# Attention pipeline of the fused layer: whole-tile PSUM evacuations, and a simpler per-step order of mixing, value products and output projection

A Trainium2 kernel in Tile, reviewed for correctness before it was run.

## The reference

~~~python
import numpy as np
import jax
import jax.numpy as jnp
def _softmax(x, axis=-1):
    return jax.nn.softmax(x, axis=axis)
def _gelu(x):
    return jax.nn.gelu(x, approximate=True)
def _silu(x):
    return jax.nn.silu(x)
def _sigmoid(x):
    return jax.nn.sigmoid(x)
def _layernorm(x, axis=-1, eps=1e-05):
    m = jnp.mean(x, axis=axis, keepdims=True)
    v = jnp.var(x, axis=axis, keepdims=True)
    return (x - m) / jnp.sqrt(v + eps)
def _scatter_add(tgt, idx, src, axis=0):
    return tgt.at[idx].add(src)
def _segment_sum(src, seg, n):
    return jax.ops.segment_sum(src, seg, n)
kernel_name = 'mk_seq_postln_d1_jaxref_r4_bf6818'
def setup_inputs(seed: int=0):
    np.random.seed(seed)
    _w = jnp.asarray
    def _L0_attn_setup():
        import jax, jax.numpy as jnp
        import numpy as np
        DIM = 256
        HEADS = 16
        HEAD_DIM = DIM // HEADS
        SCALE = HEAD_DIM ** (-0.5)
        def apply_rope(x, theta=10000.0):
            n, d = (x.shape[2], x.shape[3])
            seq = jnp.arange(n, dtype=jnp.float32)
            inv = 1.0 / theta ** (jnp.arange(0, d, 2, dtype=jnp.float32) / d)
            freqs = seq[:, None] * inv[None, :]
            cos = jnp.cos(freqs)[None, None]
            sin = jnp.sin(freqs)[None, None]
            x1, x2 = jnp.split(x, 2, axis=-1)
            return jnp.concatenate([x1 * cos - x2 * sin, x1 * sin + x2 * cos], axis=-1)
        key = jax.random.key(seed)
        ks = jax.random.split(key, 7)
        s = DIM ** (-0.5)
        return {'x': jax.random.normal(ks[0], (2, 512, DIM), dtype=jnp.float32), 'Wqkv': jax.random.normal(ks[1], (3 * DIM, DIM), dtype=jnp.float32) * s, 'bqkv': jax.random.normal(ks[2], (3 * DIM,), dtype=jnp.float32) * 0.02, 'Wpre': jax.random.normal(ks[3], (HEADS, HEADS), dtype=jnp.float32) * HEADS ** (-0.5), 'Wpost': jax.random.normal(ks[4], (HEADS, HEADS), dtype=jnp.float32) * HEADS ** (-0.5), 'Wout': jax.random.normal(ks[5], (DIM, DIM), dtype=jnp.float32) * s, 'bout': jax.random.normal(ks[6], (DIM,), dtype=jnp.float32) * 0.02}
    _L0_attn_in = _L0_attn_setup()
    def _L0_ffn_setup():
        import jax, jax.numpy as jnp
        import numpy as np
        LN_EPS = 1e-05
        NORM_EPS = 1e-12
        def _layernorm(x, gamma, beta):
            mu = x.mean(axis=-1, keepdims=True)
            var = ((x - mu) ** 2).mean(axis=-1, keepdims=True)
            return (x - mu) * jax.lax.rsqrt(var + LN_EPS) * gamma + beta
        def _l2norm(x, axis):
            n = jnp.sqrt((x ** 2).sum(axis=axis, keepdims=True))
            return x / jnp.maximum(n, NORM_EPS)
        key = jax.random.key(seed)
        ks = jax.random.split(key, 4)
        B, N, D, E, S, H = (64, 64, 256, 16, 16, 64)
        x = jax.random.normal(ks[0], (B, N, D), dtype=jnp.float32)
        mu = jax.random.normal(ks[1], (D, E, S), dtype=jnp.float32) / np.sqrt(D)
        w1 = jax.random.normal(ks[2], (E, D, H), dtype=jnp.float32) * np.sqrt(2.0 / D)
        w2 = jax.random.normal(ks[3], (E, H, D), dtype=jnp.float32) * np.sqrt(2.0 / (H + D))
        return {'x': x, 'ln_gamma': jnp.ones((D,), jnp.float32), 'ln_beta': jnp.zeros((D,), jnp.float32), 'mu': mu, 'scale': jnp.ones((1,), jnp.float32), 'w1': w1, 'b1': jnp.zeros((E, H), jnp.float32), 'w2': w2, 'b2': jnp.zeros((E, D), jnp.float32)}
    _L0_ffn_in = _L0_ffn_setup()
    _d = {'L0_attn_x': _L0_attn_in['x'], 'L0_attn_Wqkv': _L0_attn_in['Wqkv'], 'L0_attn_bqkv': _L0_attn_in['bqkv'], 'L0_attn_Wpre': _L0_attn_in['Wpre'], 'L0_attn_Wpost': _L0_attn_in['Wpost'], 'L0_attn_Wout': _L0_attn_in['Wout'], 'L0_attn_bout': _L0_attn_in['bout'], 'L0_ffn_ln_gamma': _L0_ffn_in['ln_gamma'], 'L0_ffn_ln_beta': _L0_ffn_in['ln_beta'], 'L0_ffn_mu': _L0_ffn_in['mu'], 'L0_ffn_scale': _L0_ffn_in['scale'], 'L0_ffn_w1': _L0_ffn_in['w1'], 'L0_ffn_b1': _L0_ffn_in['b1'], 'L0_ffn_w2': _L0_ffn_in['w2'], 'L0_ffn_b2': _L0_ffn_in['b2']}
    _x0 = _d['L0_attn_x']
    _d['L0_attn_x'] = jax.random.normal(jax.random.fold_in(jax.random.key(seed), 1), (4, 2048, 256), dtype=_x0.dtype)
    del _x0
    return _d
def reference(L0_attn_x, L0_attn_Wqkv, L0_attn_bqkv, L0_attn_Wpre, L0_attn_Wpost, L0_attn_Wout, L0_attn_bout, L0_ffn_ln_gamma, L0_ffn_ln_beta, L0_ffn_mu, L0_ffn_scale, L0_ffn_w1, L0_ffn_b1, L0_ffn_w2, L0_ffn_b2):
    def _L0_attn_ref(x, Wqkv, bqkv, Wpre, Wpost, Wout, bout):
        import jax, jax.numpy as jnp
        import numpy as np
        DIM = 256
        HEADS = 16
        HEAD_DIM = DIM // HEADS
        SCALE = HEAD_DIM ** (-0.5)
        def apply_rope(x, theta=10000.0):
            n, d = (x.shape[2], x.shape[3])
            seq = jnp.arange(n, dtype=jnp.float32)
            inv = 1.0 / theta ** (jnp.arange(0, d, 2, dtype=jnp.float32) / d)
            freqs = seq[:, None] * inv[None, :]
            cos = jnp.cos(freqs)[None, None]
            sin = jnp.sin(freqs)[None, None]
            x1, x2 = jnp.split(x, 2, axis=-1)
            return jnp.concatenate([x1 * cos - x2 * sin, x1 * sin + x2 * cos], axis=-1)
        b, n, _ = x.shape
        qkv = x @ Wqkv.T + bqkv
        q, k, v = jnp.split(qkv, 3, axis=-1)
        reshape = lambda t: t.reshape(b, n, HEADS, HEAD_DIM).transpose(0, 2, 1, 3)
        q, k, v = (reshape(q), reshape(k), reshape(v))
        q = apply_rope(q)
        k = apply_rope(k)
        logits = jnp.einsum('bhid,bhjd->bhij', q, k) * SCALE
        logits = jnp.einsum('bhij,gh->bgij', logits, Wpre)
        attn = jax.nn.softmax(logits, axis=-1)
        attn = jnp.einsum('bhij,gh->bgij', attn, Wpost)
        out = jnp.einsum('bhij,bhjd->bhid', attn, v)
        out = out.transpose(0, 2, 1, 3).reshape(b, n, DIM)
        return out @ Wout.T + bout
    def _L0_ffn_ref(x, ln_gamma, ln_beta, mu, scale, w1, b1, w2, b2):
        import jax, jax.numpy as jnp
        import numpy as np
        LN_EPS = 1e-05
        NORM_EPS = 1e-12
        def _layernorm(x, gamma, beta):
            mu = x.mean(axis=-1, keepdims=True)
            var = ((x - mu) ** 2).mean(axis=-1, keepdims=True)
            return (x - mu) * jax.lax.rsqrt(var + LN_EPS) * gamma + beta
        def _l2norm(x, axis):
            n = jnp.sqrt((x ** 2).sum(axis=axis, keepdims=True))
            return x / jnp.maximum(n, NORM_EPS)
        B, N, D = x.shape
        _, E, S = mu.shape
        xn = _layernorm(x, ln_gamma, ln_beta)
        x_unit = _l2norm(xn, axis=-1)
        mu_unit = _l2norm(mu, axis=0)
        logits = jnp.einsum('bnd,des->bnes', x_unit * scale, mu_unit)
        dispatch = jax.nn.softmax(logits, axis=1)
        combine = jax.nn.softmax(logits.reshape(B, N, E * S), axis=-1).reshape(B, N, E, S)
        slot_in = jnp.einsum('bnd,bnes->besd', xn, dispatch)
        h = jax.nn.gelu(jnp.einsum('besd,edh->besh', slot_in, w1) + b1[None, :, None, :], approximate=False)
        slot_out = jnp.einsum('besh,ehd->besd', h, w2) + b2[None, :, None, :]
        out = jnp.einsum('besd,bnes->bnd', slot_out, combine)
        return out
    x = L0_attn_x
    x = _layernorm(x + _L0_attn_ref(x, L0_attn_Wqkv, L0_attn_bqkv, L0_attn_Wpre, L0_attn_Wpost, L0_attn_Wout, L0_attn_bout), axis=-1)
    x = _layernorm(x + _L0_ffn_ref(x, L0_ffn_ln_gamma, L0_ffn_ln_beta, L0_ffn_mu, L0_ffn_scale, L0_ffn_w1, L0_ffn_b1, L0_ffn_w2, L0_ffn_b2), axis=-1)
    return x
_drawn_inputs = setup_inputs
def setup_inputs(seed=0):
    import zlib
    import numpy as np
    out = dict(_drawn_inputs(seed))
    spreads = {'L0_ffn_ln_gamma': (1.0, 0.6),
     'L0_ffn_ln_beta': (0.0, 0.726),
     'L0_ffn_b1': (0.0, 0.8),
     'L0_ffn_b2': (0.0, 0.318)}
    factors = {'L0_attn_bqkv': 3.563,
     'L0_attn_bout': 2.7,
     'L0_ffn_mu': 8.0,
     'L0_ffn_w1': 4.74,
     'L0_ffn_w2': 3.887}
    for name, (base, spread) in spreads.items():
        noise = np.random.default_rng([zlib.crc32(name.encode()), seed]).standard_normal(out[name].shape)
        drawn = base * np.exp(spread * noise) if base else spread * noise
        out[name] = jnp.asarray(drawn.astype(out[name].dtype))
    for name, factor in factors.items():
        out[name] = (out[name] * factor).astype(out[name].dtype)
    return out
~~~

## The kernel before

This version passed the check below.

~~~python
from contextlib import ExitStack
import numpy as np
import concourse.bass as bass
import concourse.tile as tile
from concourse import mybir
from concourse.bass import ts
from concourse.masks import make_identity
from concourse._compat import with_exitstack
F32 = mybir.dt.float32
AF = mybir.ActivationFunctionType
ALU = mybir.AluOpType
AX = mybir.AxisListType
P = 128
HEADS = 16
HEAD_DIM = 16
SCALE = HEAD_DIM ** -0.5
LN_EPS = 1e-5
NORM_EPS = 1e-12
@with_exitstack
def kernel_body(
    ctx: ExitStack,
    tc: tile.TileContext,
    x: bass.AP,
    wqkvT: bass.AP,
    bqkv: bass.AP,
    wpre: bass.AP,
    wpost: bass.AP,
    woutT: bass.AP,
    bout: bass.AP,
    gamma: bass.AP,
    beta: bass.AP,
    mu: bass.AP,
    scale: bass.AP,
    w1: bass.AP,
    b1: bass.AP,
    w2: bass.AP,
    b2: bass.AP,
    rope: bass.AP,
    out: bass.AP,
):
    nc = tc.nc
    B, N, D = x.shape
    NT = N // P
    KC = D // P
    HD = HEAD_DIM
    HH = HD // 2
    ES = mu.shape[1]
    E, _, H = w1.shape
    S = ES // E
    NP = E // 2
    HALF = N // 2
    IB = P // HEADS
    GI = 64
    HC = HEADS // KC
    ROWS = 12
    HP = HEADS // 2
    QN = N // 4
    NB = GI // IB
    HT = NT // 2
    IQ = IB // 2
    const = ctx.enter_context(tc.tile_pool(name="const", bufs=1))
    seq = ctx.enter_context(tc.tile_pool(name="seq", bufs=1))
    work = ctx.enter_context(tc.tile_pool(name="work", bufs=2))
    small = ctx.enter_context(tc.tile_pool(name="small", bufs=4))
    def row_const(ap, n, name):
        t = const.tile([P, n], F32, tag=name, name=name)
        nc.scalar.dma_start(t, ap.partition_broadcast(P))
        return t
    wmix_sb = const.tile([P, 2 * HEADS], F32, tag="wmix", name="wmix_sb")
    nc.gpsimd.memset(wmix_sb, 0.0)
    wpre_h = wpre.rearrange("(r a d) g -> a r d g", a=2, d=HD)
    for r in range(P // HP):
        i, h = divmod(r % 4, 2)
        nc.scalar.dma_start(
            wmix_sb[r * HP : (r + 1) * HP, i * HEADS : (i + 1) * HEADS], wpre_h[h, :, 0, :]
        )
    wblk_sb = const.tile([P, HEADS, IB], F32, tag="wblk", name="wblk_sb")
    nc.gpsimd.memset(wblk_sb, 0.0)
    for i in range(IB):
        nc.scalar.dma_start(
            wblk_sb[i * HEADS : (i + 1) * HEADS, :, i], wpost.rearrange("(h g) -> h g", g=HEADS)
        )
    wquad_sb = const.tile([P, HEADS, IQ], F32, tag="wquad", name="wquad_sb")
    nc.vector.tensor_add(wquad_sb, wblk_sb[:, :, :IQ], wblk_sb[:, :, IQ:])
    wout_sb = const.tile([P, KC, D], F32, tag="wout", name="wout_sb")
    nc.scalar.dma_start(wout_sb, woutT.rearrange("(c p) n -> p c n", p=P))
    bout_sb = row_const(bout, D, "bout_sb")
    scale_sb = row_const(scale, 1, "scale_sb")
    b1_sb = const.tile([P, NP], F32, tag="b1", name="b1_sb")
    nc.scalar.dma_start(b1_sb, b1)
    ident = const.tile([P, P], F32, tag="ident", name="ident")
    make_identity(nc, ident)
    eps_sb = const.tile([P, 1], F32, tag="eps", name="eps_sb")
    nc.gpsimd.memset(eps_sb, LN_EPS)
    nc.vector.tensor_scalar_mul(wmix_sb, wmix_sb, SCALE)
    odd4 = const.tile([P, 4], F32, tag="odd4", name="odd4")
    nc.gpsimd.memset(odd4, 1.0)
    nc.gpsimd.affine_select(
        out=odd4, in_=odd4, compare_op=ALU.is_ge, fill=0.0,
        base=-HD, pattern=[[-32, 4]], channel_multiplier=1,
    )
    nc.gpsimd.affine_select(
        out=odd4, in_=odd4, compare_op=ALU.is_ge, fill=0.0,
        base=31, pattern=[[32, 4]], channel_multiplier=-1,
    )
    odd1 = const.tile([P, 1], F32, tag="odd1", name="odd1")
    nc.vector.tensor_reduce(odd1, odd4, AX.X, ALU.max)
    hmask = const.tile([P, 2], F32, tag="hmask", name="hmask")
    nc.vector.tensor_scalar(hmask[:, 0:1], odd1, -1.0, 1.0, ALU.mult, ALU.add)
    nc.vector.tensor_copy(hmask[:, 1:2], odd1)
    odd = const.tile([P, KC, GI], mybir.dt.int32, tag="odd", name="odd")
    nc.vector.tensor_copy(odd, odd1.unsqueeze(2).to_broadcast([P, KC, GI]))
    psum = {}
    def carve(room, *shapes):
        at, parts = 0, []
        for shape in shapes:
            n = int(np.prod(shape))
            part = room[:, at : at + n]
            if len(shape) == 2:
                part = part.rearrange("p (a c) -> p a c", c=shape[1])
            elif len(shape) == 3:
                part = part.rearrange("p (a c d) -> p a c d", c=shape[1], d=shape[2])
            parts.append(part)
            at += n
        return parts
    def k2(shape, name):
        return work.tile(shape, F32, tag="rows", name=name, bufs=ROWS)
    def evac(i, dst, src):
        if i % 2 == 0:
            nc.vector.tensor_copy(dst, src)
        else:
            nc.scalar.copy(dst, src)
    def exp_rows(lhs, rhs, e, name):
        halves, m2 = [], small.tile([P, 2], F32, tag="m2", name=f"m2_{name}")
        for j in range(2):
            pl = psum["l"].tile([P, HALF], F32, tag="l", name=f"l_{name}_{j}")
            for c in range(KC):
                for n0 in range(0, HALF, 512):
                    n1 = min(n0 + 512, HALF)
                    nc.tensor.matmul(
                        pl[:, n0:n1],
                        lhs[:, c, :],
                        rhs[:, c, j * HALF + n0 : j * HALF + n1],
                        start=(c == 0),
                        stop=(c == KC - 1),
                    )
            nc.vector.tensor_reduce(m2[:, j : j + 1], pl, AX.X, ALU.max, negate=True)
            halves.append(pl)
        m = small.tile([P, 1], F32, tag="m", name=f"m_{name}")
        nc.vector.tensor_tensor(m, m2[:, 0:1], m2[:, 1:2], ALU.min)
        z2 = small.tile([P, 2], F32, tag="z2", name=f"z2_{name}")
        for j, pl in enumerate(halves):
            nc.scalar.activation(
                e[:, ts(j, HALF)], pl, AF.Exp, bias=m, accum_out=z2[:, j : j + 1]
            )
        rz = small.tile([P, 1], F32, tag="rz", name=f"rz_{name}")
        nc.vector.tensor_add(rz, z2[:, 0:1], z2[:, 1:2])
        nc.vector.reciprocal(rz, rz)
        return e, rz
    def times_rows(e, v, name):
        po = psum["t"].tile([P, 512], F32, tag="t", name=f"o_{name}")
        G = 4
        def turn(g):
            pt = psum["t"].tile([P, G, P], F32, tag="t", name=f"t_{name}_{g}")
            for k in range(G):
                nc.tensor.transpose(pt[:, k, :], e[:, ts(g * G + k, P)], ident)
            et = k2([P, G, P], f"et_{name}_{g}")
            evac(g, et, pt)
            return et
        et = turn(0)
        for g in range(NT // G):
            nxt = turn(g + 1) if (g + 1) * G < NT else None
            for k in range(G):
                t = g * G + k
                nc.tensor.matmul(
                    po[:, :D], et[:, k, :], v[:, t, :], start=(t == 0), stop=(t == NT - 1)
                )
            et = nxt
        return po
    def norm_stats(src, t, st):
        nc.vector.bn_stats(st[:, t, :], src)
    def norm_finish(st, name):
        mv = small.tile([P, NT, 2], F32, tag="mv", name=f"mv_{name}", bufs=2)
        for t in range(NT):
            nc.vector.bn_aggr(mv[:, t, :], st[:, t, :])
        rstd = small.tile([P, NT], F32, tag="rstd", name=f"rstd_{name}", bufs=2)
        nc.scalar.activation(rstd, mv[:, :, 1], AF.Sqrt, bias=eps_sb)
        nc.vector.reciprocal(rstd, rstd)
        return mv, rstd
    def norm_apply(dst, src, mv, rstd, t):
        nc.vector.tensor_scalar(
            dst, src, mv[:, t, 0:1], rstd[:, t : t + 1], ALU.subtract, ALU.mult
        )
    def new_stats(name):
        return small.tile([P, NT, 6], F32, tag="st", name=f"st_{name}", bufs=2)
    def load_x(b, t, xt):
        nc.sync.dma_start(xt, x[b, ts(t, P), :])
        return xt
    def qkv(b):
        room = work.tile([P, HT * HEADS * GI], F32, tag="aT0", name=f"wq_{b}", bufs=1)
        wqkv_sb, bqkv_sb, rope_sb = carve(room, [KC, 3 * D], [3 * D], [NT, 4 * HH])
        nc.scalar.dma_start(wqkv_sb, wqkvT.rearrange("(c p) n -> p c n", p=P))
        nc.scalar.dma_start(bqkv_sb, bqkv.partition_broadcast(P))
        nc.scalar.dma_start(rope_sb, rope.rearrange("(t p) k -> p t k", p=P))
        qT = seq.tile([P, NT, KC, P], F32, tag="qT", name=f"qT_{b}")
        kT = seq.tile([P, KC, N], F32, tag="kT", name=f"kT_{b}")
        v = seq.tile([P, NT, D], F32, tag="v", name=f"v_{b}")
        def project(t):
            xt = load_x(b, t, k2([P, D], f"x_{b}_{t}"))
            px = psum["t"].tile([P, 4, P], F32, tag="t", name=f"px_{b}_{t}")
            for c in range(KC):
                nc.tensor.transpose(px[:, c, :], xt[:, ts(c, P)], ident)
            xT = k2([P, KC, P], f"xT_{b}_{t}")
            nc.scalar.copy(xT, px[:, :KC, :])
            pqk = psum["t"].tile([P, 512], F32, tag="t", name=f"pqk_{b}_{t}")
            pv = psum["t"].tile([P, 512], F32, tag="t", name=f"pv_{b}_{t}")
            for c in range(KC):
                nc.tensor.matmul(
                    pqk[:, : 2 * D], xT[:, c, :], wqkv_sb[:, c, : 2 * D],
                    start=(c == 0), stop=(c == KC - 1),
                )
            for c in range(KC):
                nc.tensor.matmul(
                    pv[:, :D], xT[:, c, :], wqkv_sb[:, c, 2 * D :],
                    start=(c == 0), stop=(c == KC - 1),
                )
            qk = k2([P, 2 * HEADS, 2, HH], f"qk_{b}_{t}")
            nc.vector.tensor_add(
                qk.rearrange("p h a d -> p (h a d)"), pqk[:, : 2 * D], bqkv_sb[:, : 2 * D]
            )
            nc.vector.tensor_add(v[:, t, :], pv[:, :D], bqkv_sb[:, 2 * D :])
            cc = rope_sb[:, t, : 2 * HH].unsqueeze(1).to_broadcast([P, 2 * HEADS, 2 * HH])
            ss = [
                rope_sb[:, t, (2 + a) * HH : (3 + a) * HH].unsqueeze(1).to_broadcast([P, 2 * HEADS, HH])
                for a in range(2)
            ]
            r = k2([P, 2 * HEADS, 2, HH], f"r_{b}_{t}")
            s = k2([P, 2 * HEADS, 2, HH], f"s_{b}_{t}")
            nc.vector.tensor_mul(
                r.rearrange("p h a d -> p h (a d)"), qk.rearrange("p h a d -> p h (a d)"), cc
            )
            for a in range(2):
                nc.gpsimd.tensor_mul(s[:, :, a, :], qk[:, :, 1 - a, :], ss[a])
            nc.vector.tensor_add(r, r, s)
            return r.rearrange("p h a d -> p (h a d)")
        def turn(t, r):
            pr = psum["t"].tile([P, 4, P], F32, tag="t", name=f"pr_{b}_{t}")
            for c in range(2 * KC):
                nc.tensor.transpose(pr[:, c, :], r[:, ts(c, P)], ident)
            nc.vector.tensor_copy(qT[:, t], pr[:, :KC, :])
            nc.scalar.copy(kT[:, :, ts(t, P)], pr[:, KC:, :])
        r = project(0)
        for t in range(NT):
            nxt = project(t + 1) if t + 1 < NT else None
            turn(t, r)
            r = nxt
        return qT, kT, v
    def attention(b, y, qT, kT, v):
        keep = tc.keep_in_program_order
        def matmul(*args, **kw):
            keep(nc.tensor.matmul(*args, **kw))
        st = new_stats(f"a{b}")
        n_pairs = N // (2 * IB)
        state = {}
        raws = {}
        def pair_of_banks(name):
            return psum["a"].tile([P, 2 * 512], F32, tag="a", name=name)
        def pair_q(n):
            qb = work.tile([P, KC, 2, 4, 2, 2, 2], F32, tag="qb", name=f"qb_{b}_{n}", bufs=3)
            t, t0 = divmod(n * 2 * IB, P)
            for g in range(2):
                for x in range(2):
                    d = 2 * x + g
                    for s0, s1 in ((0, 4 - d), (4 - d, 4)):
                        if s0 == s1:
                            continue
                        i0 = t0 + x * IB + (s0 + d) % 4 * 2
                        i1 = i0 + (s1 - s0) * 2
                        shape = [P, KC, i1 - i0, 2]
                        nc.gpsimd.tensor_tensor(
                            qb[:, :, g, s0:s1, :, :, x].rearrange("p c s i h -> p c (s i) h"),
                            qT[:, t, :, i0:i1].unsqueeze(3).to_broadcast(shape),
                            hmask.unsqueeze(1).unsqueeze(1).to_broadcast(shape),
                            ALU.mult,
                        )
            return qb
        def raw_banks(n, c):
            if c == 0:
                raws[n] = {
                    "qb": pair_q(n),
                    "from": work.tile([P, HP, QN], F32, tag="raw", name=f"raw_{b}_{n}"),
                }
            qb = raws[n]["qb"]
            prs = []
            for r in range(4):
                if r % 2 == 0:
                    pr = pair_of_banks(f"s_{b}_{n}_{c}_{r}")
                prs.append(pr[:, ts(r % 2, QN)])
                rows = slice(32 * r, 32 * (r + 1))
                for q in range(4):
                    matmul(
                        prs[r][32 * q : 32 * (q + 1), :],
                        qb[rows, c, q % 2].rearrange("p s i h x -> p (s i h x)"),
                        kT[rows, c, ts(q, QN)],
                        start=True,
                        stop=True,
                    )
            raw = raws[n]["from"]
            return [lambda eng, r=r: eng(raw[:, 4 * c + r, :], prs[r]) for r in range(4)]
        def raw_rows(n):
            raw = raws[n]["from"]
            for j in range(2):
                raws[n][j] = [
                    work.tile([P, HALF], F32, tag="rows", name=f"rows_{b}_{n}_{j}_{x}", bufs=ROWS)
                    for x in range(2)
                ]
            for x in range(2):
                for q in range(2):
                    for j in range(2):
                        p0 = 32 * (2 * j + q)
                        keep(nc.sync.dma_start(raws[n][j][x][:, ts(q, QN)], raw[p0 + x : p0 + 32 : 2]))
        def logits(n, j):
            if j == 0:
                state[n] = {
                    "m2": small.tile([P, 2, 2], F32, tag="m2", name=f"m2_{b}_{n}"),
                    "z2": small.tile([P, 2, 2], F32, tag="z2", name=f"z2_{b}_{n}"),
                }
            s = state[n]
            pls = [pair_of_banks(f"l_{b}_{n}_{j}_{x}") for x in range(2)]
            for x in range(2):
                for h in range(2):
                    for q in range(4):
                        c = (q + 2 * x + h) % 4
                        matmul(
                            pls[x][32 * c : 32 * (c + 1), ts(h, 512)],
                            wmix_sb[32 * q : 32 * (q + 1), :],
                            raws[n][j][x][32 * q : 32 * (q + 1), ts(h, 512)],
                            start=True,
                            stop=True,
                        )
            s["l", j] = pls
            s["e", j] = raws[n][j]
            if j == 1:
                raws.pop(n)
        def top(n, j, x):
            s = state[n]
            keep(
                nc.vector.tensor_reduce(
                    s["m2"][:, x, j : j + 1], s["l", j][x], AX.X, ALU.max, negate=True
                )
            )
        def expo(n, j, x):
            s = state[n]
            keep(
                nc.scalar.activation(
                    s["e", j][x], s["l", j][x], AF.Exp,
                    bias=s["m2"][:, x, j : j + 1], accum_out=s["z2"][:, x, j : j + 1],
                )
            )
        def shares(n):
            s = state[n]
            m2 = s["m2"]
            m = small.tile([P, 2, 1], F32, tag="m", name=f"m_{b}_{n}")
            keep(nc.vector.tensor_tensor(m, m2[:, :, 0:1], m2[:, :, 1:2], ALU.min))
            f = small.tile([P, 2, 2], F32, tag="f", name=f"f_{b}_{n}")
            keep(nc.vector.tensor_tensor(f, m.to_broadcast([P, 2, 2]), m2, ALU.subtract))
            keep(nc.scalar.activation(f, f, AF.Exp))
            s["f"] = f
        def weights(n):
            s = state[n]
            f = s["f"]
            zf = small.tile([P, 2, 2], F32, tag="zf", name=f"zf_{b}_{n}")
            keep(nc.vector.tensor_tensor(zf, f, s["z2"], ALU.mult))
            z = small.tile([P, 2, 1], F32, tag="rz", name=f"z_{b}_{n}")
            keep(nc.vector.tensor_tensor(z, zf[:, :, 0:1], zf[:, :, 1:2], ALU.add))
            keep(nc.vector.reciprocal(z, z))
            keep(nc.vector.tensor_tensor(f, f, z.to_broadcast([P, 2, 2]), ALU.mult))
            s["w"] = []
            for x, blk in enumerate((wquad_sb, wblk_sb)):
                shape = [P, 2, blk.shape[1] * blk.shape[2]]
                w = work.tile(shape, F32, tag=f"w{x}", name=f"w{x}_{b}_{n}", bufs=2)
                nc.gpsimd.tensor_tensor(
                    w,
                    blk.rearrange("p g i -> p (g i)").unsqueeze(1).to_broadcast(shape),
                    f[:, x, :].unsqueeze(2).to_broadcast(shape),
                    ALU.mult,
                )
                s["w"].append(w)
        aT = {}
        def mix(n, j):
            s = state[n]
            grp, k = divmod(2 * n, NB)
            if k == 0:
                aT[grp, j] = work.tile(
                    [P, HT, HEADS, GI], F32, tag=f"aT{j}", name=f"aT_{b}_{grp}_{j}", bufs=1
                )
            at = aT[grp, j]
            e, w = s["e", j], [w[:, j, :] for w in s["w"]]
            pts = [pair_of_banks(f"t_{b}_{n}_{j}_{x}") for x in (1, 0)][::-1]
            def quads():
                for a in range(HT):
                    for r in range(2):
                        for c in range(2):
                            k0, o0 = a * P + 64 * c, r * 512 + a * HEADS * IQ
                            matmul(
                                pts[0][64 * c : 64 * (c + 1), o0 : o0 + HEADS * IQ],
                                e[0][64 * r : 64 * (r + 1), k0 : k0 + 64],
                                w[0][64 * r : 64 * (r + 1)],
                                start=True, stop=True,
                            )
            def full(a0, a1):
                for a in range(a0, a1):
                    matmul(pts[1][:, ts(a, P)], e[1][:, ts(a, P)], w[1], start=True, stop=True)
            def copy(eng, x, r):
                tiles, i0, ni = (
                    (slice(0, HT), k * IB + r * IQ, IQ) if x == 0 else (ts(r, HT // 2), (k + 1) * IB, IB)
                )
                dst = at[:, tiles, :, i0 : i0 + ni]
                src = pts[x][:, ts(r, 512)]
                eng(dst, src.rearrange("p (a g i) -> p a g i", a=dst.shape[1], g=HEADS))
            return quads, full, copy
        outT, xs, todo = {}, {}, []
        def values(grp, j):
            at = aT.pop((grp, j))
            po = pair_of_banks(f"o_{b}_{grp}_{j}").rearrange("p (f n) -> p f n", f=KC)
            po = po[:, :, : 2 * GI].rearrange("p f (a i) -> p f a i", a=2)
            def part(a0, a1):
                for a in range(a0, a1):
                    for hf in range(KC):
                        for c in range(4):
                            g0 = 2 * (4 * hf + c)
                            matmul(
                                po[32 * c : 32 * (c + 1), hf].rearrange("p a i -> p (a i)"),
                                v[:, j * HT + a, g0 * HD : (g0 + 2) * HD],
                                at[:, a, g0 : g0 + 2, :].rearrange("p a i -> p (a i)"),
                                start=(a == 0),
                                stop=(a == HT - 1),
                            )
            def copy():
                it, half = divmod(grp, P // GI)
                if half == 0 and j == 0:
                    outT[it] = work.tile([P, KC, P], F32, tag="ao", name=f"aoT_{b}_{it}", bufs=1)
                dst = outT[it][:, :, ts(half, GI)]
                own = dst
                if j == 1:
                    own = work.tile([P, KC, GI], F32, tag="ao1", name=f"ao1_{b}_{grp}", bufs=1)
                keep(nc.vector.tensor_copy(own, po[:, :, 0, :]))
                keep(nc.vector.copy_predicated(own, odd, po[:, :, 1, :]))
                if j == 1:
                    keep(nc.vector.tensor_add(dst, dst, own))
                    if half == P // GI - 1:
                        todo.append(it)
                elif half == P // GI - 1:
                    xt = work.tile([P, D], F32, tag="x", name=f"xr_{b}_{it}", bufs=1)
                    xs[it] = load_x(b, it, xt)
                    nc.gpsimd.tensor_add(xt, xt, bout_sb)
            return part, copy
        def finish(it):
            oT = outT.pop(it)
            pz = pair_of_banks(f"pz_{b}_{it}")
            for c in range(KC):
                matmul(
                    pz[:, :D], oT[:, c, :], wout_sb[:, c, :], start=(c == 0), stop=(c == KC - 1)
                )
            keep(nc.vector.tensor_add(y[:, it, :], pz[:, :D], xs.pop(it)))
            keep(nc.vector.bn_stats(st[:, it, :], y[:, it, :]))
        def V(dst, src):
            keep(nc.vector.tensor_copy(dst, src))
        def S_(dst, src):
            keep(nc.scalar.copy(dst, src))
        per = GI // (2 * IB)
        for n in range(2):
            for c in range(KC):
                for f, eng in zip(raw_banks(n, c), (V, S_, V, S_)):
                    f(eng)
            raw_rows(n)
        for n in range(n_pairs + 2):
            cur, nxt, prv = n < n_pairs, n + 2 < n_pairs, 0 < n <= n_pairs
            for j in range(2):
                raw = raw_banks(n + 2, j) if nxt else []
                if cur:
                    logits(n, j)
                while todo:
                    finish(todo.pop())
                grp, late = divmod(2 * n + j - 2 * per - 1, 2 * per)
                val = grp >= 0 and late < 2 and grp < N // GI
                quads, full, t_copy = mix(n - 1, j) if prv else [lambda *args: None] * 3
                part, o_copy = values(grp, late) if val else [lambda *args: None] * 2
                full(0, HT // 2)
                part(0, HT // 2)
                if val:
                    full(HT // 2, 3 * HT // 4)
                    part(HT // 2, HT)
                    full(3 * HT // 4, HT)
                    quads()
                else:
                    quads()
                    full(HT // 2, HT)
                for f, eng in zip(raw, (S_, S_, S_, V)):
                    f(eng)
                if cur:
                    top(n, j, 0)
                    expo(n, j, 0)
                    top(n, j, 1)
                    expo(n, j, 1)
                    if j == 1:
                        shares(n)
                t_copy(V, 1, 0)
                o_copy()
                t_copy(S_, 1, 1)
                t_copy(V, 0, 0)
                t_copy(S_, 0, 1)
                if j == 1:
                    if cur:
                        weights(n)
                    if nxt:
                        raw_rows(n + 2)
                    if prv:
                        state.pop(n - 1)
        while todo:
            finish(todo.pop())
        mv, rstd = norm_finish(st, f"a{b}")
        for t in range(NT):
            norm_apply(y[:, t, :], y[:, t, :], mv, rstd, t)
    def moe(b, y):
        room = work.tile([P, HT * HEADS * GI], F32, tag="aT0", name=f"wm_{b}", bufs=1)
        w1_sb, w2_sb, *es = carve(room, [KC, E, H], [NP, D], *[[N]] * (ES // P))
        for c in range(KC):
            nc.scalar.dma_start(
                w1_sb[:, c], w1[:, c * P : (c + 1) * P, :].rearrange("e p h -> p e h")
            )
        nc.scalar.dma_start(w2_sb, w2.rearrange("r k d -> k r d"))
        room = work.tile([P, HT * HEADS * GI], F32, tag="aT1", name=f"wn_{b}", bufs=1)
        gamma_sb, beta_sb, b2_sb, hd, mun, sq, ones, rmu = carve(
            room, [D], [D], [ES // P, D], [NP, 2 * S], [KC, ES], [KC, ES], [P], [ES]
        )
        nc.scalar.dma_start(gamma_sb, gamma.partition_broadcast(P))
        nc.scalar.dma_start(beta_sb, beta.partition_broadcast(P))
        nc.scalar.dma_start(b2_sb, b2.rearrange("(c p) d -> p c d", p=P))
        nc.gpsimd.memset(hd, 0.0)
        nc.gpsimd.memset(ones, 1.0)
        nc.scalar.dma_start(mun, mu.rearrange("(c p) e -> p c e", p=P))
        st = new_stats(f"m{b}")
        for t in range(NT):
            norm_stats(y[:, t, :], t, st)
        nc.gpsimd.tensor_mul(sq, mun, mun)
        pn = psum["t"].tile([P, 512], F32, tag="t", name=f"pn_{b}")
        for c in range(KC):
            nc.tensor.matmul(pn[:, :ES], ones, sq[:, c], start=(c == 0), stop=(c == KC - 1))
        nc.scalar.activation(rmu, pn[:, :ES], AF.Sqrt)
        nc.vector.tensor_scalar_max(rmu, rmu, NORM_EPS)
        nc.vector.reciprocal(rmu, rmu)
        for c in range(KC):
            nc.vector.tensor_mul(mun[:, c], mun[:, c], rmu)
        mv, rstd = norm_finish(st, f"m{b}")
        xn = seq.tile([P, NT, D], F32, tag="v", name=f"xn_{b}")
        ss = small.tile([P, NT], F32, tag="ss", name=f"ss_{b}", bufs=2)
        for t in range(NT):
            norm_apply(xn[:, t, :], y[:, t, :], mv, rstd, t)
            nc.gpsimd.tensor_mul(xn[:, t, :], xn[:, t, :], gamma_sb)
            nc.gpsimd.tensor_add(xn[:, t, :], xn[:, t, :], beta_sb)
            junk = k2([P, D], f"sq_{b}_{t}")
            nc.scalar.activation(junk, xn[:, t, :], AF.Square, accum_out=ss[:, t : t + 1])
        rn = small.tile([P, NT], F32, tag="rn", name=f"rn_{b}", bufs=2)
        nc.scalar.activation(rn, ss, AF.Sqrt)
        nc.vector.tensor_scalar_max(rn, rn, NORM_EPS)
        nc.vector.reciprocal(rn, rn)
        uT = seq.tile([P, KC, N], F32, tag="kT", name=f"uT_{b}")
        for t in range(NT):
            u = k2([P, D], f"u_{b}_{t}")
            nc.vector.tensor_scalar(
                u, xn[:, t, :], rn[:, t : t + 1], scale_sb, ALU.mult, ALU.mult
            )
            pu = psum["t"].tile([P, 4, P], F32, tag="t", name=f"pu_{b}_{t}")
            for c in range(KC):
                nc.tensor.transpose(pu[:, c, :], u[:, ts(c, P)], ident)
            evac(t, uT[:, :, ts(t, P)], pu[:, :KC, :])
        si = k2([P, ES // P, D], f"si_{b}")
        ers = [exp_rows(mun[:, :, ts(c, P)], uT, es[c], f"d{b}_{c}") for c in range(ES // P)]
        for c, (e, rz) in enumerate(ers):
            po = times_rows(e, xn, f"d{b}_{c}")
            nc.vector.tensor_scalar_mul(si[:, c, :], po[:, :D], rz)
        siT = k2([P, KC, ES], f"siT_{b}")
        for k in range(KC):
            pt = psum["t"].tile([P, 4, P], F32, tag="t", name=f"ps_{b}_{k}")
            for c in range(ES // P):
                nc.tensor.transpose(pt[:, c, :], si[:, c, ts(k, P)], ident)
            evac(k, siT[:, k, :].rearrange("p (c q) -> p c q", q=P), pt[:, : ES // P, :])
        ph = psum["t"].tile([P, 512], F32, tag="t", name=f"ph_{b}")
        for r in range(NP):
            for k in range(KC):
                nc.tensor.matmul(
                    ph[:, ts(r, 2 * S)],
                    w1_sb[:, k, 2 * r : 2 * r + 2, :].rearrange("p e h -> p (e h)"),
                    siT[:, k, ts(r, 2 * S)],
                    start=(k == 0),
                    stop=(k == KC - 1),
                )
        hb = k2([P, NP, 2 * S], f"hb_{b}")
        nc.vector.tensor_add(
            hb,
            ph[:, : NP * 2 * S].rearrange("p (r s) -> p r s", s=2 * S),
            b1_sb.unsqueeze(2).to_broadcast([P, NP, 2 * S]),
        )
        for a in range(2):
            nc.scalar.activation(
                hd[a * H : (a + 1) * H, :, ts(a, S)], hb[a * H : (a + 1) * H, :, ts(a, S)], AF.Gelu
            )
        per = P // (2 * S)
        pso = psum["t"].tile([P, ES // P, D], F32, tag="t", name=f"pso_{b}")
        for r in range(NP):
            a = (r % per) * 2 * S
            nc.tensor.matmul(
                pso[a : a + 2 * S, r // per, :], hd[:, r, :], w2_sb[:, r, :], start=True, stop=True
            )
        so = k2([P, ES // P, D], f"so_{b}")
        nc.vector.tensor_add(so, pso, b2_sb)
        st = new_stats(f"f{b}")
        def slot_weights(t):
            pl = psum["t"].tile([P, 512], F32, tag="t", name=f"pc_{b}_{t}")
            for c in range(KC):
                nc.tensor.matmul(
                    pl[:, :ES], uT[:, c, ts(t, P)], mun[:, c, :], start=(c == 0), stop=(c == KC - 1)
                )
            m = small.tile([P, 1], F32, tag="m", name=f"mc_{b}_{t}")
            nc.vector.tensor_reduce(m, pl[:, :ES], AX.X, ALU.max, negate=True)
            ce = k2([P, ES], f"ce_{b}_{t}")
            z = small.tile([P, 1], F32, tag="zc", name=f"zc_{b}_{t}")
            nc.scalar.activation(ce, pl[:, :ES], AF.Exp, bias=m, accum_out=z)
            rz = small.tile([P, 1], F32, tag="rzc", name=f"rzc_{b}_{t}")
            nc.vector.reciprocal(rz, z)
            return ce, rz
        def combine(t, ce, rz):
            pt = psum["t"].tile([P, 4, P], F32, tag="t", name=f"pct_{b}_{t}")
            for c in range(ES // P):
                nc.tensor.transpose(pt[:, c, :], ce[:, ts(c, P)], ident)
            cT = k2([P, ES // P, P], f"cT_{b}_{t}")
            evac(t, cT, pt[:, : ES // P, :])
            po = psum["t"].tile([P, 512], F32, tag="t", name=f"pf_{b}_{t}")
            for c in range(ES // P):
                nc.tensor.matmul(
                    po[:, :D], cT[:, c, :], so[:, c, :], start=(c == 0), stop=(c == ES // P - 1)
                )
            nc.vector.scalar_tensor_tensor(
                y[:, t, :], po[:, :D], rz, y[:, t, :], ALU.mult, ALU.add
            )
            norm_stats(y[:, t, :], t, st)
        cr = slot_weights(0)
        for t in range(NT):
            nxt = slot_weights(t + 1) if t + 1 < NT else None
            combine(t, *cr)
            cr = nxt
        mv, rstd = norm_finish(st, f"f{b}")
        for t in range(NT):
            norm_apply(y[:, t, :], y[:, t, :], mv, rstd, t)
        q = max(NT // 4, 1)
        for i in range(0, NT, q):
            nc.sync.dma_start(
                out[b, i * P : (i + q) * P, :].rearrange("(t p) d -> p t d", p=P),
                y[:, i : i + q, :],
            )
    def stage_psum(**bufs):
        stack = ExitStack()
        for name, n in bufs.items():
            psum[name] = stack.enter_context(
                tc.tile_pool(name=f"ps_{name}", bufs=n, space=bass.MemoryType.PSUM)
            )
        return stack
    for b in range(B):
        with stage_psum(t=8):
            heads = qkv(b)
        y = heads[0].rearrange("p t c i -> p t (c i)")
        with stage_psum(a=4):
            attention(b, y, *heads)
        with stage_psum(l=2, t=4):
            moe(b, y)
def _rope_table(n):
    inv = np.float32(1.0) / np.float32(10000.0) ** (
        np.arange(0, HEAD_DIM, 2, dtype=np.float32) / np.float32(HEAD_DIM)
    )
    f = (np.arange(n, dtype=np.float32)[:, None] * inv[None, :].astype(np.float32)).astype(np.float64)
    c, s = np.cos(f), np.sin(f)
    return np.concatenate([c, c, -s, s], axis=1).astype(np.float32)
def kernel(**inputs):
    import concourse.bacc as _bacc
    from concourse.bass_utils import run_bass_kernel_spmd as _run
    a = {k: np.asarray(v) for k, v in inputs.items()}
    x = a["L0_attn_x"]
    E, D, H = a["L0_ffn_w1"].shape
    S = a["L0_ffn_mu"].shape[2]
    ins = {
        "x": x,
        "wqkvT": a["L0_attn_Wqkv"].T,
        "bqkv": a["L0_attn_bqkv"],
        "wpre": np.repeat(a["L0_attn_Wpre"].T, HEAD_DIM, axis=0),
        "wpost": a["L0_attn_Wpost"].T.reshape(-1),
        "woutT": a["L0_attn_Wout"].T,
        "bout": a["L0_attn_bout"],
        "gamma": a["L0_ffn_ln_gamma"],
        "beta": a["L0_ffn_ln_beta"],
        "mu": a["L0_ffn_mu"].reshape(D, E * S),
        "scale": a["L0_ffn_scale"],
        "w1": a["L0_ffn_w1"],
        "b1": a["L0_ffn_b1"].reshape(E // 2, 2 * H).T,
        "w2": a["L0_ffn_w2"].reshape(E // 2, 2 * H, D),
        "b2": np.repeat(a["L0_ffn_b2"], S, axis=0),
        "rope": _rope_table(x.shape[1]),
    }
    nc = _bacc.Bacc("TRN2", target_bir_lowering=False, num_devices=1)
    arrays, args = {}, []
    for name, v in ins.items():
        v = np.ascontiguousarray(v)
        arrays[f"in_{name}_dram"] = v
        args.append(
            nc.dram_tensor(f"in_{name}_dram", v.shape, mybir.dt.from_np(v.dtype), kind="ExternalInput").ap()
        )
    args.append(nc.dram_tensor("out_0_dram", x.shape, F32, kind="ExternalOutput").ap())
    with tile.TileContext(nc) as tc:
        kernel_body(tc, *args)
    r = _run(nc, [arrays], core_ids=[0])
    return r.results[0]["out_0_dram"]
~~~

## The change

The change cuts the number of PSUM evacuations in the attention loop by copying each two-bank tile with one instruction instead of two. Raw scores and mixed weights now leave as one ScalarE copy and one VectorE copy per pair of tiles. The interleaving of the mixing and value matmuls is replaced by a plain order: all full-array products, then the 64-row quads, then the values. The softmax weights are computed before the value evacuation so that the next step's mixing can start sooner, and the output projection's evacuation is deferred behind the softmax work.

~~~diff
--- before.py
+++ after.py
@@ -290,24 +290,24 @@
                     "qb": pair_q(n),
                     "from": work.tile([P, HP, QN], F32, tag="raw", name=f"raw_{b}_{n}"),
                 }
             qb = raws[n]["qb"]
-            prs = []
+            prs = [pair_of_banks(f"s_{b}_{n}_{c}_{u}") for u in range(2)]
             for r in range(4):
-                if r % 2 == 0:
-                    pr = pair_of_banks(f"s_{b}_{n}_{c}_{r}")
-                prs.append(pr[:, ts(r % 2, QN)])
                 rows = slice(32 * r, 32 * (r + 1))
                 for q in range(4):
                     matmul(
-                        prs[r][32 * q : 32 * (q + 1), :],
+                        prs[r // 2][32 * q : 32 * (q + 1), ts(r % 2, QN)],
                         qb[rows, c, q % 2].rearrange("p s i h x -> p (s i h x)"),
                         kT[rows, c, ts(q, QN)],
                         start=True,
                         stop=True,
                     )
             raw = raws[n]["from"]
-            return [lambda eng, r=r: eng(raw[:, 4 * c + r, :], prs[r]) for r in range(4)]
+            def copy(eng, u):
+                r = 4 * c + 2 * u
+                eng(raw[:, r : r + 2, :].rearrange("p r k -> p (r k)"), prs[u])
+            return copy
         def raw_rows(n):
             raw = raws[n]["from"]
             for j in range(2):
                 raws[n][j] = [
@@ -374,19 +374,19 @@
             z = small.tile([P, 2, 1], F32, tag="rz", name=f"z_{b}_{n}")
             keep(nc.vector.tensor_tensor(z, zf[:, :, 0:1], zf[:, :, 1:2], ALU.add))
             keep(nc.vector.reciprocal(z, z))
             keep(nc.vector.tensor_tensor(f, f, z.to_broadcast([P, 2, 2]), ALU.mult))
-            s["w"] = []
-            for x, blk in enumerate((wquad_sb, wblk_sb)):
+            s["w"] = {}
+            for x, blk in ((1, wblk_sb), (0, wquad_sb)):
                 shape = [P, 2, blk.shape[1] * blk.shape[2]]
                 w = work.tile(shape, F32, tag=f"w{x}", name=f"w{x}_{b}_{n}", bufs=2)
                 nc.gpsimd.tensor_tensor(
                     w,
                     blk.rearrange("p g i -> p (g i)").unsqueeze(1).to_broadcast(shape),
                     f[:, x, :].unsqueeze(2).to_broadcast(shape),
                     ALU.mult,
                 )
-                s["w"].append(w)
+                s["w"][x] = w
         aT = {}
         def mix(n, j):
             s = state[n]
             grp, k = divmod(2 * n, NB)
@@ -394,49 +394,51 @@
                 aT[grp, j] = work.tile(
                     [P, HT, HEADS, GI], F32, tag=f"aT{j}", name=f"aT_{b}_{grp}_{j}", bufs=1
                 )
             at = aT[grp, j]
-            e, w = s["e", j], [w[:, j, :] for w in s["w"]]
+            e, w = s["e", j], {x: w[:, j, :] for x, w in s["w"].items()}
             pts = [pair_of_banks(f"t_{b}_{n}_{j}_{x}") for x in (1, 0)][::-1]
-            def quads():
-                for a in range(HT):
-                    for r in range(2):
-                        for c in range(2):
-                            k0, o0 = a * P + 64 * c, r * 512 + a * HEADS * IQ
-                            matmul(
-                                pts[0][64 * c : 64 * (c + 1), o0 : o0 + HEADS * IQ],
-                                e[0][64 * r : 64 * (r + 1), k0 : k0 + 64],
-                                w[0][64 * r : 64 * (r + 1)],
-                                start=True, stop=True,
-                            )
-            def full(a0, a1):
-                for a in range(a0, a1):
-                    matmul(pts[1][:, ts(a, P)], e[1][:, ts(a, P)], w[1], start=True, stop=True)
-            def copy(eng, x, r):
-                tiles, i0, ni = (
-                    (slice(0, HT), k * IB + r * IQ, IQ) if x == 0 else (ts(r, HT // 2), (k + 1) * IB, IB)
-                )
-                dst = at[:, tiles, :, i0 : i0 + ni]
-                src = pts[x][:, ts(r, 512)]
-                eng(dst, src.rearrange("p (a g i) -> p a g i", a=dst.shape[1], g=HEADS))
-            return quads, full, copy
+            for a in range(HT):
+                matmul(pts[1][:, ts(a, P)], e[1][:, ts(a, P)], w[1], start=True, stop=True)
+            for a in range(HT):
+                for r in range(2):
+                    for c in range(2):
+                        k0, o0 = a * P + 64 * c, r * 512 + a * HEADS * IQ
+                        matmul(
+                            pts[0][64 * c : 64 * (c + 1), o0 : o0 + HEADS * IQ],
+                            e[0][64 * r : 64 * (r + 1), k0 : k0 + 64],
+                            w[0][64 * r : 64 * (r + 1)],
+                            start=True, stop=True,
+                        )
+            def copy(eng, x):
+                dst = at[:, :, :, (k + x) * IB : (k + x + 1) * IB]
+                if x == 0:
+                    eng(
+                        dst.rearrange("p a g (r i) -> p r (a g) i", i=IQ),
+                        pts[0].rearrange("p (r t i) -> p r t i", r=2, i=IQ),
+                    )
+                else:
+                    eng(
+                        dst.rearrange("p a g i -> p (a g) i"),
+                        pts[1].rearrange("p (t i) -> p t i", i=IB),
+                    )
+            return copy
         outT, xs, todo = {}, {}, []
         def values(grp, j):
             at = aT.pop((grp, j))
             po = pair_of_banks(f"o_{b}_{grp}_{j}").rearrange("p (f n) -> p f n", f=KC)
             po = po[:, :, : 2 * GI].rearrange("p f (a i) -> p f a i", a=2)
-            def part(a0, a1):
-                for a in range(a0, a1):
-                    for hf in range(KC):
-                        for c in range(4):
-                            g0 = 2 * (4 * hf + c)
-                            matmul(
-                                po[32 * c : 32 * (c + 1), hf].rearrange("p a i -> p (a i)"),
-                                v[:, j * HT + a, g0 * HD : (g0 + 2) * HD],
-                                at[:, a, g0 : g0 + 2, :].rearrange("p a i -> p (a i)"),
-                                start=(a == 0),
-                                stop=(a == HT - 1),
-                            )
+            for a in range(HT):
+                for hf in range(KC):
+                    for c in range(4):
+                        g0 = 2 * (4 * hf + c)
+                        matmul(
+                            po[32 * c : 32 * (c + 1), hf].rearrange("p a i -> p (a i)"),
+                            v[:, j * HT + a, g0 * HD : (g0 + 2) * HD],
+                            at[:, a, g0 : g0 + 2, :].rearrange("p a i -> p (a i)"),
+                            start=(a == 0),
+                            stop=(a == HT - 1),
+                        )
             def copy():
                 it, half = divmod(grp, P // GI)
                 if half == 0 and j == 0:
                     outT[it] = work.tile([P, KC, P], F32, tag="ao", name=f"aoT_{b}_{it}", bufs=1)
@@ -453,73 +455,63 @@
                 elif half == P // GI - 1:
                     xt = work.tile([P, D], F32, tag="x", name=f"xr_{b}_{it}", bufs=1)
                     xs[it] = load_x(b, it, xt)
                     nc.gpsimd.tensor_add(xt, xt, bout_sb)
-            return part, copy
+            return copy
         def finish(it):
             oT = outT.pop(it)
             pz = pair_of_banks(f"pz_{b}_{it}")
             for c in range(KC):
                 matmul(
                     pz[:, :D], oT[:, c, :], wout_sb[:, c, :], start=(c == 0), stop=(c == KC - 1)
                 )
-            keep(nc.vector.tensor_add(y[:, it, :], pz[:, :D], xs.pop(it)))
-            keep(nc.vector.bn_stats(st[:, it, :], y[:, it, :]))
+            def copy():
+                keep(nc.vector.tensor_add(y[:, it, :], pz[:, :D], xs.pop(it)))
+                keep(nc.vector.bn_stats(st[:, it, :], y[:, it, :]))
+            return copy
         def V(dst, src):
             keep(nc.vector.tensor_copy(dst, src))
         def S_(dst, src):
             keep(nc.scalar.copy(dst, src))
         per = GI // (2 * IB)
+        none = lambda *args: None
         for n in range(2):
             for c in range(KC):
-                for f, eng in zip(raw_banks(n, c), (V, S_, V, S_)):
-                    f(eng)
+                raw_copy = raw_banks(n, c)
+                raw_copy(S_, 0)
+                raw_copy(V, 1)
             raw_rows(n)
         for n in range(n_pairs + 2):
             cur, nxt, prv = n < n_pairs, n + 2 < n_pairs, 0 < n <= n_pairs
             for j in range(2):
-                raw = raw_banks(n + 2, j) if nxt else []
+                raw_copy = raw_banks(n + 2, j) if nxt else none
                 if cur:
                     logits(n, j)
-                while todo:
-                    finish(todo.pop())
+                f_copy = finish(todo.pop()) if todo else none
+                t_copy = mix(n - 1, j) if prv else none
                 grp, late = divmod(2 * n + j - 2 * per - 1, 2 * per)
                 val = grp >= 0 and late < 2 and grp < N // GI
-                quads, full, t_copy = mix(n - 1, j) if prv else [lambda *args: None] * 3
-                part, o_copy = values(grp, late) if val else [lambda *args: None] * 2
-                full(0, HT // 2)
-                part(0, HT // 2)
-                if val:
-                    full(HT // 2, 3 * HT // 4)
-                    part(HT // 2, HT)
-                    full(3 * HT // 4, HT)
-                    quads()
-                else:
-                    quads()
-                    full(HT // 2, HT)
-                for f, eng in zip(raw, (S_, S_, S_, V)):
-                    f(eng)
+                o_copy = values(grp, late) if val else none
+                raw_copy(S_, 0)
+                raw_copy(V, 1)
                 if cur:
                     top(n, j, 0)
                     expo(n, j, 0)
                     top(n, j, 1)
                     expo(n, j, 1)
                     if j == 1:
                         shares(n)
-                t_copy(V, 1, 0)
+                f_copy()
+                t_copy(V, 1)
+                t_copy(S_, 0)
+                if cur and j == 1:
+                    weights(n)
                 o_copy()
-                t_copy(S_, 1, 1)
-                t_copy(V, 0, 0)
-                t_copy(S_, 0, 1)
                 if j == 1:
-                    if cur:
-                        weights(n)
                     if nxt:
                         raw_rows(n + 2)
                     if prv:
                         state.pop(n - 1)
-        while todo:
-            finish(todo.pop())
         mv, rstd = norm_finish(st, f"a{b}")
         for t in range(NT):
             norm_apply(y[:, t, :], y[:, t, :], mv, rstd, t)
     def moe(b, y):
~~~

## The check

The check is the build for the chip, then a run in the instruction-level simulator with its race detector on. The run must end, and the outputs must be finite and agree with the reference within bounds. The ways it can end:

A. it passes
B. a data race: two accesses to the same memory (SBUF, PSUM or DRAM) that nothing orders, a PSUM bank conflict among them
C. a semaphore race: a wait that different increments can meet, or an increment or clear that is not ordered with a wait and can change what the wait sees
D. deadlock or hang: instructions wait on each other for ever, whether the build finds the cycle, the simulator stops, or the run times out
E. NaN or inf turns up in an output or on the way
F. wrong values: finite, but they differ from the reference by more than the check allows
G. a read of memory that was never written or still holds another tile's data, or an access out of bounds
H. the build refuses the kernel: no space, an operand or instruction that the hardware rules do not allow, or a check of the builder such as low-precision accumulation
I. the chip stops the program with an error

## The review, before the run

**PSUM slots and deadlock (highest risk).** Pool `a` has four slots of two banks, which is all eight banks. One step first-writes, in PE order, s0, s1, l0, l1, then pz if present, t1, t0, then po if present.

`finish` runs at time 2n+j = 16·it+19. Subtracting 9 and taking mod 8 gives late = 2, so `val` is false there and pz and po never share a step. The maximum is seven tiles.

The three late tiles take slots freed by s0, s1, l0 and l1. Those are freed by `raw_copy(S_, 0)`, `raw_copy(V, 1)`, `top` and `expo`, none of which needs a later matmul.

VectorE order is raw, top, top, shares, f_copy, t1, weights, o_copy. ScalarE order is raw, expo, expo, the shares exp, t0. `weights` waits only on `z2` and on `f` from ScalarE, both earlier. The next step's four tiles wait on `expo`, f_copy or o_copy, t1 and t0, so no cycle forms. The old trace also wrote all these tiles before most of their evacuations.

**Removed tail loop (least trusted place).** `while todo: finish(todo.pop())` after the loop is gone, and only one `finish` runs per step. The last group is 31. Its `values(31, 1)` needs 2n+j−9 = 249, so n=129, j=0. Its `o_copy` appends it=15, and the step n=129, j=1 still runs `finish` and `f_copy`. The range `n_pairs + 2` = 130 includes it. Appends are 16 steps apart, so one pop suffices and every row of `st` and `y` is written.

**Raw copy layout.** Row block r goes to `prs[r // 2]`, bank r%2. `raw[:, r : r + 2, :]` starting at 4c+2u receives exactly those two blocks, in order. All four quadrants of both banks are written. Each row tile keeps its own bank.

**Mix copy layout, x=0.** `at` has free strides 1024, 64, 1. Since 1024 = 16·64, `(a g)` merges to 128 steps of 64. The destination is [2 step 4][128 step 64][4], and the source `(r t i)` is [2 step 512][128 step 4][4]. This matches the old per-r copies. It has three free dims, as the old APs had, and merging a non-unit stride already occurs in `pair_q`.

**Mix copy layout, x=1.** `(a g) i` against `(t i)` with i=8 covers 1024 columns, ordered like `wblk_sb`. The `w` dict is keyed by x, so the reversed build order cannot swap operands.

**Banks against engines.** ScalarE and VectorE evacuate different tiles, and expo follows top through `m2`. Per the Trainium skill's PSUM page, different engines must not meet on a bank and quadrant; the two-bank reads stay inside one tile, as `top` and `expo` already did.

**Accumulation groups.** In `values` each (hf, c) owns its own bank and quadrant, with `start=(a == 0)`, so the Trainium skill's PSUM rule on clearing the written-bits is respected. Quads put r=0 and r=1 in different banks.

**aT reuse (bufs=1).** aT0 of group g is last read at time 8g+9 and rewritten at 8g+10. aT1 is last read at 8g+10 and rewritten at 8g+11. Both matmul sets precede the copies that need the slot. V and S write interleaved but disjoint columns, as before.

**Other buffers.**
- `rows`: 12 slots hold pairs n, n+1 and n+2. Pair n−1 ends with `mix(n - 1, 1)`, before `raw_rows(n + 2)`.
- `w0`/`w1`, two buffers each: pair n−2 is finished one pair earlier.
- `raw`, two buffers: the rows DMA of pair n was issued two pairs before pair n+2 needs the slot.
- `ao`: freed by `finish(it)` at 16·it+19, next written at 16·it+25.
- `x`: loaded at 16·it+17, consumed by `f_copy` at 16·it+19.
- `y` aliases `qT`: `finish(it)` runs while `pair_q` already reads tile it+1.

**Edges.** At n=0, and wherever `mix` or `values` is absent, `none(*args)` accepts every call. Negative `grp` is rejected. Closures bind per call.

**Numerics.** The same products are summed in the same accumulation order.

Chances: A 0.92, B 0.015, C 0.005, D 0.02, E 0.003, F 0.012, G 0.007, H 0.015, I 0.003.

Forecast: A.

## The result

The version passed the check. It also gave the right result on a Trainium2 chip.

## An earlier try

An earlier version of this change deadlocked:

~~~text
DeadlockException: Deadlock detected!
Tile xr_0_1_4688 (needed by I-4689, InstDMACopy from kernel.py::197) is waiting for a slot of tag 'x' of pool 'work' (bufs=1); all of that tag's slots are held by xr_0_0_2723.
Tile qb_0_15_3722 (needed by I-3723, InstTensorTensor from kernel.py::280) is waiting for a slot of tag 'qb' of pool 'work' (bufs=3); all of that tag's slots are held by qb_0_12_3024, qb_0_13_3234, qb_0_14_3444.
Tile t_0_8_1_0_2943 (needed by I-2952, InstMatmult from kernel.py::261) is waiting for a slot of tag 'a' of pool 'ps_a' (bufs=4); all of that tag's slots are held by l_0_9_1_0_2923, l_0_9_1_1_2924, s_0_11_1_1_2906, t_0_8_1_1_2942.
If the tiles on a line above must be live at the same time, raise bufs= for their tag or give some of them another tag.
  line 710, in kernel: with tile.TileContext(nc) as tc:
~~~

From that version to this one:

~~~diff
--- before.py
+++ after.py
@@ -464,8 +464,10 @@
                 matmul(
                     pz[:, :D], oT[:, c, :], wout_sb[:, c, :], start=(c == 0), stop=(c == KC - 1)
                 )
-            keep(nc.vector.tensor_add(y[:, it, :], pz[:, :D], xs.pop(it)))
-            keep(nc.vector.bn_stats(st[:, it, :], y[:, it, :]))
+            def copy():
+                keep(nc.vector.tensor_add(y[:, it, :], pz[:, :D], xs.pop(it)))
+                keep(nc.vector.bn_stats(st[:, it, :], y[:, it, :]))
+            return copy
         def V(dst, src):
             keep(nc.vector.tensor_copy(dst, src))
         def S_(dst, src):
@@ -484,9 +486,8 @@
                 raw_copy = raw_banks(n + 2, j) if nxt else none
                 if cur:
                     logits(n, j)
+                f_copy = finish(todo.pop()) if todo else none
                 t_copy = mix(n - 1, j) if prv else none
-                while todo:
-                    finish(todo.pop())
                 grp, late = divmod(2 * n + j - 2 * per - 1, 2 * per)
                 val = grp >= 0 and late < 2 and grp < N // GI
                 o_copy = values(grp, late) if val else none
@@ -499,6 +500,7 @@
                     expo(n, j, 1)
                     if j == 1:
                         shares(n)
+                f_copy()
                 t_copy(V, 1)
                 t_copy(S_, 0)
                 if cur and j == 1:
@@ -509,8 +511,6 @@
                         raw_rows(n + 2)
                     if prv:
                         state.pop(n - 1)
-        while todo:
-            finish(todo.pop())
         mv, rstd = norm_finish(st, f"a{b}")
         for t in range(NT):
             norm_apply(y[:, t, :], y[:, t, :], mv, rstd, t)
~~~

## Which parts matter

Each of these was run through the same check:

- the change without its part at lines 294 to 302 (from `prs = []`) of the kernel before: was refused by the build ("AssertionError: tensor_copy free size mismatch: AP[0] has 1024 elements per partition, AP[1] has 512 elements per partition /   line 669, in kernel_body: attention(b, y, *heads) /   line 483, in attention: raw_copy(S_, 0)")

## Why

**PSUM slots in the step that runs `finish`.** An earlier try deadlocked here, so this place decides. Pool `a` has four slots. The dump's `t_0_8_1_0` comes from `mix(8, 1)`, which is called in step n=9, j=1. The holders `s_0_11_1_1` and `l_0_9_1_0`/`l_0_9_1_1` come from `raw_banks(11, 1)` and `logits(9, 1)` of the same step. Since 2·9+1 = 19 = 16·0+19, this is also the step of `finish(0)`.

Code order of that step in the earlier try:
1. the matmuls of s0, s1, l0, l1
2. `mix`: t1, then t0
3. `finish`: the pz matmuls, then at once `keep(nc.vector.tensor_add(y[:, it, :], pz[:, :D], xs.pop(it)))`
4. `raw_copy(S_, 0)`, then `raw_copy(V, 1)`, then `top` and `expo`

ScalarE emptied s0, and t1 took that slot, so s0 is missing from the holders. The next tile, t0, needed the slot of s1, of an l tile or of t1. The copies of s1 and t1 and both `top` reductions stand behind the `tensor_add` in VectorE's kept order, and each `expo` waits for its `top`. The `tensor_add` needs pz, whose matmuls stand behind t0's in PE order. That closes the cycle.

The other two lines of the dump fit as consequences. `xr_0_0` is read by that stuck `tensor_add`. `qb_0_12` belongs to `raw_banks(12, 0)`, called in step n=10, behind the blocked PE.

In this version `f_copy = finish(todo.pop()) if todo else none` stands before `mix`, and `f_copy()` runs after `top`, `expo` and `shares`. So pz, t1 and t0 wait for slots freed by raw copies and `expo`, none of which stands behind an instruction that needs pz. The next step's four tiles wait for l1, pz, t1 and t0, all emptied by instructions that need only matmuls already issued.

**Which half of the repair was needed.** The two moves came together, and neither alone was run. The kernel before had `finish` ahead of `mix` with an immediate add and passed, because pz could take the pair of banks that ScalarE alone emptied. By the code, either move alone seems to break the cycle.

**The removed tail loop.** The last `values(31, 1)` falls at 2n+j = 258, so n=129, j=0, and its `o_copy` appends 15. The step n=129, j=1 still runs `finish`, because the loop is `range(n_pairs + 2)`. One trip fewer would leave row block 15 of `st` unwritten and that of `y`, which aliases `qT`, without its result (not run). Appends are 16 steps apart, so one pop per step is enough.

**Raw evacuation shape.** `prs[u]` is a whole 1024-column tile and `raw[:, r : r + 2, :]` is 2·512 columns. Keeping the old half-tile `prs` beside the new copy was refused: "AP[0] has 1024 elements per partition, AP[1] has 512 elements per partition". A wrong `r` of equal size would pass this size check (not run).

**Mix evacuation layout.** For x=0 the destination walks r by 4, (a g) by 64, then i, against the source order `(r t i)`. The pass covers the values and the legality of the merged pattern. Swapping r and t in the source view would scramble keys and queries (not run).

**Buffers used again.** aT0 of group g is last read at 8g+9 and rewritten at 8g+10; aT1 follows one step later. `w0` and `w1` have two buffers, and pair n−2 is finished before pair n's weights are written.

## On a chip

The version also gave the right result on a Trainium2 chip, so the main question is closed for these inputs. The Trainium skill's PSUM page says that two engines on one bank and quadrant at once raise an error and can return wrong data. By the code each s, t, pz and po tile is read by one engine after its matmuls, and an l tile by VectorE's `top` and then by ScalarE's `expo`, which needs the result of `top`; nothing shown says how many chip runs were made.

## The review in hindsight

The review forecast A and was right. The deciding step was writing out the VectorE order, "raw, top, top, shares, f_copy, t1, weights, o_copy", and noting that the slots for the late tiles are freed by instructions "none of which needs a later matmul". That is exactly the condition the earlier try broke, where the add that reads pz stood ahead of the copy of s1.

Its step count also holds: `finish` at 16·it+19 matches the step that the dump of the earlier try points to.

Two weak points remain. The sentence "The old trace also wrote all these tiles before most of their evacuations" is no argument for safety: it is equally true of the earlier try, which deadlocked. What matters is which evacuation stands behind which matmul in each engine's order.

It also named the removed tail loop as the least trusted place, although it had put PSUM slots first in order of risk. The tail loop is closed by one count. The place of the pz matmuls in PE order, taken together with the place of their add in VectorE order, is the part where a reordering can deadlock, as the earlier try shows.

## What to carry to other kernels

When matmuls and evacuations are kept in program order and a step writes more PSUM tiles than the pool has slots, list each engine's order and check, for every tile past the last free slot, that the instruction freeing its slot does not stand behind one that needs a later matmul. Moving a small matmul past another group while its evacuation stays ahead of others on the same engine can close a cycle although no data dependency changed. In the dump, place the waiting tile and its holders in code order first; the other lines may only be consequences. When two evacuations become one, change producer and consumer together: a size mismatch is refused by the build, as the run with the old producer shows.
